# A change to a kernel

A Trainium2 kernel in raw Bass. Each change is traced through the code before it is run; then its result is given, and at the end why.

## The inputs

The reference program's inputs, by name, type and shape:

~~~text
x: float32 [32, 56, 128]
ctx_1024: float32 [32, 1500, 128]
mask_BxSxS2_bk1: bool [32, 56, 1500]
g_xattn: float32 [2]
g_ffn: float32 [2]
L0_xattn_Wq: float32 [128, 128]
L0_xattn_Wk: float32 [128, 128]
L0_xattn_Wv: float32 [128, 128]
L0_xattn_Wp: float32 [128, 128]
L0_xattn_bp: float32 [128]
L0_xattn_lq1: float32 [4]
L0_xattn_lk1: float32 [4]
L0_xattn_lq2: float32 [4]
L0_xattn_lk2: float32 [4]
L0_xattn_subln_w: float32 [8]
L0_ffn_router_w: float32 [8, 128]
L0_ffn_router_b: float32 [8]
L0_ffn_w_up: float32 [8, 256, 128]
L0_ffn_w_down: float32 [8, 128, 256]
L0_ffn_shared_w_up: float32 [1, 256, 128]
L0_ffn_shared_w_down: float32 [1, 128, 256]
L1_xattn_Wq: float32 [128, 128]
L1_xattn_bq: float32 [128]
L1_xattn_Wk: float32 [128, 128]
L1_xattn_bk: float32 [128]
L1_xattn_Wv: float32 [128, 128]
L1_xattn_bv: float32 [128]
L1_xattn_Wo: float32 [128, 128]
L1_xattn_bo: float32 [128]
L1_ffn_w12: float32 [8, 512, 128]
L1_ffn_w3: float32 [8, 128, 256]
L1_ffn_gate_w: float32 [8, 128]
~~~

## The kernel

This version passes the check below. Parts that the changes do not touch are left out, as marked.

~~~python
import math
from contextlib import ExitStack
import numpy as np
import concourse.bass as bass
from concourse import mybir
F32 = mybir.dt.float32
F16 = mybir.dt.float16
U8 = mybir.dt.uint8
ALU = mybir.AluOpType
ACT = mybir.ActivationFunctionType
AX = mybir.AxisListType
B, SQ, D, SK = 32, 56, 128, 1500
TOKENS = B * SQ
TT = 2 * SQ
NTT = TOKENS // TT
CH = 4
NCH = NTT // CH
CW = CH * TT
VH, VD = 16, 8
KT = 125
NKT = SK // KT
THIRD = 4
NTHIRD = NKT // THIRD
TK = THIRD * KT
NE = 8
FF = 256
EPS = 1e-5
# ... lines 28 to 31 left out
SLOTS = 3
# ... lines 33 to 35 left out
        self.heads, self.hd = heads, hd
        self.group_dims = group_dims
        self.groups = D // group_dims
        self.group_heads = group_dims // hd
        self.group_cols = self.group_heads * SQ
        self.masked = masked
# ... lines 42 to 48 left out
        self.pieces = self.pair_tiles * NTHIRD
        self.o_cols = self.cols // 4
        self.uses_f = 2
L0 = Layer("L0", 32, 4, 32, False)
L1 = Layer("L1", 16, 8, 16, True)
def at_least(eng, sem, value):
    if isinstance(value, int) and value <= 0:
        return
    eng.wait_ge(sem, value)
def build(nc, a, out):
    ctx = ExitStack()
    with ctx:
        def sb(name, shape, dt=F32):
            return ctx.enter_context(nc.sbuf_tensor(name, shape, dt))
        def sem(name):
            return ctx.enter_context(nc.semaphore(name))
        score_ps = [ctx.enter_context(nc.psum_tensor(f"score_ps{i}", [128, 2, 512], F32)) for i in range(2)]
        max_ps = [ctx.enter_context(nc.psum_tensor(f"max_ps{i}", [128, 512], F32)) for i in range(2)]
        acc_ps = ctx.enter_context(nc.psum_tensor("acc_ps", [128, 512], F32))
        spare_ps = ctx.enter_context(nc.psum_tensor("spare_ps", [128, 512], F32))
        bank = [score_ps[0][:, 0, :], score_ps[0][:, 1, :], score_ps[1][:, 0, :], score_ps[1][:, 1, :],
                max_ps[0][:, :], max_ps[1][:, :], acc_ps[:, :], spare_ps[:, :]]
        X = sb("X", [TT, NTT, D])
# ... lines 72 to 74 left out
        neg_half = sb("neg_half", [128, 64])
        tg = sb("tg", [128, 4])
        lam = sb("lam", [SQ, 16])
        keep = sb("keep", [TT, NTT])
        small = {n: sb(n, s) for n, s in (
# ... lines 80 to 86 stand in the diff
        qstack = [sb(f"qstack{i}", [128, L0.cols], F16) for i in range(SLOTS)]
        vext = [sb(f"vext{i}", [KT, NKT, VH // 2, 32]) for i in range(SLOTS)]
        probs = [sb(f"probs{i}", [KT, 2 * 896]) for i in range(2)]
        ctx_in = sb("ctx_in", [KT, NKT, D])
        ctxT = sb("ctxT", [128, SK])
# ... lines 92 to 105 stand in the diff
        rms = sb("rms", [SQ, 2, VH])
        attn_n = sb("attn_n", [SQ, VH, VD])
        s_in = sem("inputs_loaded")
        s_set = sem("vector_setup")
        s_tanh = sem("tanh_done")
# ... lines 111 to 127 left out
        with nc.Block() as block:
# ... lines 129 to 142 left out
            def _(dve):
# ... lines 144 to 153 left out
                for i in range(2):
                    link(nc.vector.tensor_scalar(small[f"WpT{i}"][:, :], small[f"WpT{i}"][:, :], tg[:, i:i + 1], None, ALU.mult))
                    link(nc.vector.tensor_scalar(small[f"bp{i}"][:, :], small[f"bp{i}"][:, :], tg[0:TT, i:i + 1], None, ALU.mult))
                    link(nc.vector.tensor_scalar(small[f"WkT{i}"][:, :], small[f"WkT{i}"][:, :], QK_UP, None, ALU.mult))
                link(nc.vector.tensor_scalar(small["bk1"][:, :], small["bk1"][:, :], QK_UP, None, ALU.mult))
            @block.scalar
            def _(act):
# ... lines 161 to 171 stand in the diff
        project(T, 0)
        normalise(T, "norm0f", None)
        feed_forward(T, 0)
        normalise(T, "norm1", 1)
        attend(T, L1)
# ... lines 177 to 185 left out
def apart(eng):
    eng.nop(nofuse=True)
def chain(eng, s):
    count = [0]
    def link(instruction):
        count[0] += 1
        instruction.then_inc(s, 1)
        eng.wait_ge(s, count[0])
# ... lines 194 to 202 left out
def normalise(T, tag, layer):
    nc, a, sem, bank = T["nc"], T["a"], T["sem"], T["bank"]
    X, XnT, ident, small = T["X"], T["XnT"], T["ident"], T["small"]
# ... lines 206 to 211 left out
    s_xn = sem(tag + "_normalised")
    s_xt = sem(tag + "_transposed")
    s_xnt = sem(tag + "_xnt_ready")
    s_qn = sem(tag + "_queries_projected")
    s_qs = sem(tag + "_queries_scaled")
# ... lines 217 to 233 stand in the diff
            def wide(v):
                return v.unsqueeze(2).to_broadcast([TT, CH, D])
            def first(c):
                x = X[:, CH * c:CH * c + CH, :]
                s = [st[:, k, CH * c:CH * c + CH] for k in range(6)]
# ... lines 239 to 256 left out
            if layer == 1:
# ... lines 258 to 261 left out
                for c in range(NCH):
                    dve.wait_ge(s_qn, c + 1)
                    dst = xn[:, CH * c:CH * c + CH, :]
                    ps = bank[4 + c][0:TT, :].rearrange("p (t d) -> p t d", t=CH)
                    bq = small["bq1"][:, :].unsqueeze(1).to_broadcast([TT, CH, D])
                    link(nc.vector.tensor_tensor(dst, ps, bq, ALU.add))
                    nc.vector.tensor_tensor(dst, dst, wide(keep[:, CH * c:CH * c + CH]), ALU.mult).then_inc(s_qs, 1)
# ... lines 269 to 275 stand in the diff
                pool.wait_ge(s_var, c + 1)
                nc.gpsimd.tensor_tensor(st[:, 4, CH * c:CH * c + CH], st[:, 3, CH * c:CH * c + CH],
                                        T["neg_half"][0:TT, 0:CH], ALU.pow).then_inc(s_rstd, 1)
        @block.tensor
        def _(pe):
            for c in range(NCH):
                pe.wait_ge(s_xn, c + 1)
                for t in range(CH):
                    last = nc.tensor.transpose(bank[c][:, TT * t:TT * t + TT], xn[:, CH * c + t, :], ident[0:TT, 0:TT])
# ... lines 285 to 287 left out
            for c in range(NCH):
                pe.wait_ge(s_xnt, c + 1)
                for t in range(CH):
                    last = nc.tensor.matmul(bank[4 + c][0:TT, D * t:D * t + D],
# ... lines 292 to 294 left out
            for c in range(NCH):
                pe.wait_ge(s_qs, c + 1)
                for t in range(CH):
                    last = nc.tensor.transpose(bank[c][:, TT * t:TT * t + TT], xn[:, CH * c + t, :], ident[0:TT, 0:TT])
                last.then_inc(s_qt, 1)
        @block.scalar
        def _(act):
# ... lines 302 to 306 left out
            if layer == 0:
                for c in range(NCH):
                    act.wait_ge(s_qn, c + 1)
                    nc.scalar.activation(xn[:, CH * c:CH * c + CH, :].rearrange("p t d -> p (t d)"), bank[4 + c][0:TT, :],
                                         ACT.Copy, scale=head_scale).then_inc(s_qs, 1)
            for c in range(NCH):
                act.wait_ge(s_qt, c + 1)
                nc.scalar.activation(T["qh"][:, CW * c:CW * c + CW], bank[c][:, 0:CW], ACT.Copy).then_inc(s_qh, 1)
def attend(T, L):
# ... lines 316 to 345 stand in the diff
    s_av = sem(L.name + "_weighted_values_done")
    s_piece = sem(L.name + "_max_scores_ready")
    s_red = sem(L.name + "_max_reduced")
    s_neg = sem(L.name + "_negative_max_ready")
# ... lines 350 to 367 stand in the diff
        return sorted(uses, key=lambda u: where[u])
    FULL = len(spare_uses(True, True, True))
    PROLOGUE = 2 * len(prep) + 1
    FIRST = PROLOGUE + len(prep) + 1
    LOOPS = (B - 5) // SLOTS
    class At:
        def __init__(self, j, c):
            self.j, self.c = j, c
            self.n = j * SLOTS + c
            self.slot = c % SLOTS
            self.turn = j + c // SLOTS
        def plus(self, d):
            return At(self.j, self.c + d)
    def iterations(eng, body, prologue=None, epilogue=None):
        if prologue:
            prologue()
        body(At(0, 0), PROLOGUE, spare_uses(False, True, True), False, True, True)
        with eng.Fori(0, LOOPS) as j:
            for c in range(1, 1 + SLOTS):
                at = At(j, c)
                body(at, (at.n - 1) * FULL + FIRST, spare_uses(True, True, True), True, True, True)
        before = FIRST + SLOTS * LOOPS * FULL
        for n in range(SLOTS * LOOPS + 1, B):
            has_m, has_p = n + 1 < B, n + 2 < B
            uses = spare_uses(True, has_m, has_p)
            body(At(0, n), before, uses, True, has_m, has_p)
            before += len(uses)
        if epilogue:
            epilogue(before)
    def copied_out(at, kind, i):
        p = at.plus(2)
        return {"T": (s_ctxT, NTHIRD * p.n + i + 1), "K": (s_kl, NTHIRD * p.n + i + 1),
                "V": (s_v, NTHIRD * p.n + i + 1), "M": (s_mr, at.n + 2),
# ... lines 401 to 411 stand in the diff
            for i in range(SLOTS):
                for g in range(NG):
                    sp.dma_start(kstack[i][R - 2:R, g, :], a["ones_rows"]).then_inc(s_const, 16)
                if L.masked:
                    for g in range(NG):
                        sp.dma_start(qstack[i][3 * GD:3 * GD + SQ, g, :], a["big_ident"]).then_inc(s_const, 16)
            sp.wait_ge(s_const, CONST)
            def load(at):
                sp.dma_start(ctx_in[:, :, :],
                             a["ctx"][bass.ds(at.n, 1), :, :].rearrange("b (p t) d -> (b p) t d", t=NKT)).then_inc(s_ctx, 16)
# ... lines 422 to 445 stand in the diff
                    row = L.score_rows + part
                    sp.dma_start(T["qstack"][at.slot][row:row + 1, 0:L.cols],
# ... lines 448 to 457 stand in the diff
                if has_p:
# ... lines 459 to 484 stand in the diff
                        pool.wait_ge(s_ks[prev.slot], K_INC * (prev.turn + 1))
                    apart(pool)
# ... lines 487 to 502 stand in the diff
            def use(at, kind, i, before):
                if before:
                    pe.wait_ge(*copied_out(*before))
                p = at.plus(2)
                if kind == "T":
                    if i == 0:
                        pe.wait_ge(s_ctx, 16 * (p.n + 1))
                    for t in range(THIRD):
                        last = nc.tensor.transpose(spare_ps[:, KT * t:KT * t + KT], ctx_in[:, THIRD * i + t, :], ident[0:KT, 0:KT])
# ... lines 512 to 515 left out
                if kind == "V":
                    for t in range(THIRD):
                        k = TK * i + KT * t
                        last = nc.tensor.matmul(spare_ps[0:KT, D * t:D * t + D], ctxT[:, k:k + KT], Wv[:, :], start=True, stop=True)
# ... lines 520 to 523 left out
                if kind == "F":
                    pe.wait_ge(s_os, at.n)
                    apart(pe)
                    for b in range(2 * S):
                        k = (i * 2 * S + b) * SQ
                        last = nc.tensor.transpose(spare_ps[0:SQ, 128 * b:128 * b + 128], out_sb[:, k:k + SQ], ident[:, :])
                    last.then_inc(s_ready, 1)
                if kind == "A":
                    pe.wait_ge(s_attn, at.n)
                    apart(pe)
                    nc.tensor.transpose(spare_ps[:, 0:SQ], attn_n[:, :, :].rearrange("q h d -> q (h d)"), ident[0:SQ, 0:SQ]).then_inc(s_ready, 1)
            def search(at, p):
                u, third = p // NTHIRD, p % NTHIRD
# ... lines 537 to 543 stand in the diff
                                 start=True, stop=True).then_inc(s_piece, 1)
            def scores(at, t, h):
                number = (at.n * NKT + t) * H + h
                at_least(pe, s_exp, number - 1)
                if t == 0 and h == 0:
                    pe.wait_ge(s_mrow[at.slot], M_INC * (at.turn + 1))
                buf = score_ps[number_parity(t, h)]
                for k in range(L.half_groups):
                    g = h * L.half_groups + k
                    per_bank = L.half_groups // 2
                    o = (k % per_bank) * GC
                    last = nc.tensor.matmul(buf[0:KT, k // per_bank, o:o + GC], kstack[at.slot][0:R, g, KT * t:KT * t + KT],
                                            qstack[at.slot][0:R, g, :], start=True, stop=True)
# ... lines 557 to 576 stand in the diff
                    for kind, i in prep:
                        use(At(0, n - 2), kind, i, before)
                        before = (At(0, n - 2), kind, i)
# ... lines 580 to 585 stand in the diff
                    nonlocal before
# ... lines 587 to 609 stand in the diff
                    before = (At(0, B), kind, i)
            iterations(pe, body, prologue, epilogue)
        @block.scalar
# ... lines 613 to 619 stand in the diff
                    nc.scalar.activation(ctxT[:, TK * i:TK * i + TK], spare_ps[:, 0:TK], ACT.Copy).then_inc(s_ctxT, 1)
                if kind == "K":
                    if i == 0 and not (isinstance(p.n, int) and p.n == 0):
                        prev = p.plus(-1)
                        act.wait_ge(s_ks[prev.slot], K_INC * (prev.turn + 1))
                    if L is L0:
                        nc.scalar.activation(khl[:, 0, TK * i:TK * i + TK], spare_ps[:, 0:TK], ACT.Copy).then_inc(s_kh, 1)
                    else:
                        nc.scalar.activation(khl[:, 0, TK * i:TK * i + TK], spare_ps[:, 0:TK], ACT.Identity,
                                             bias=small["bk1"][:, :]).then_inc(s_kh, 1)
                if kind == "V":
# ... lines 631 to 636 stand in the diff
                number = (at.n * NKT + t) * H + h
                act.wait_ge(s_scores, number + 1)
                if h == 0:
                    at_least(act, s_av, at.n * NKT + t - 1)
                nc.scalar.activation(probs[t % 2][:, 896 * h:896 * h + 896].rearrange("k (b c) -> k b c", b=2),
                                     score_ps[(t * H + h) % 2][0:KT, :, 0:448], ACT.Exp, scale=EXP_SCALE).then_inc(s_exp, 1)
# ... lines 643 to 645 left out
            def prologue():
# ... lines 647 to 651 left out
            def body(at, base, uses, has_f, has_m, has_p):
                for t in range(NKT):
# ... lines 654 to 658 left out
                        copy_output(at.n)
                    for kind, i, number in at_step(uses, base, t, 1):
                        drain(at, kind, i, number)
            def epilogue(before):
                copy_output(B)
# ... lines 664 to 676 stand in the diff
                    p = at.plus(2)
                    dve.wait_ge(s_kh, NTHIRD * p.n + i + 1)
                    if L is L0:
                        nc.vector.tensor_tensor(khl[:, 1, TK * i:TK * i + TK], spare_ps[:, 0:TK],
                                                khl[:, 0, TK * i:TK * i + TK], ALU.subtract).then_inc(s_kl, 1)
                    else:
                        nc.vector.scalar_tensor_tensor(khl[:, 1, TK * i:TK * i + TK], spare_ps[:, 0:TK], small["bk1"][:, :],
                                                       khl[:, 0, TK * i:TK * i + TK], ALU.add, ALU.subtract).then_inc(s_kl, 1)
                if kind == "M":
                    m = at.plus(1)
                    high, low = max_rows[0:L.pair_tiles, 0, :], max_rows[0:L.pair_tiles, 1, :]
                    nc.vector.tensor_scalar(high, spare_ps[0:L.pair_tiles, 0:TT], 1.0 / BIG, None, ALU.mult).then_inc(s_high, 1)
# ... lines 689 to 733 stand in the diff
                                     AX.X).then_inc(s_red, 1)
                if p == L.pieces - 1:
                    dve.wait_ge(s_red, (at.n + 1) * L.pieces)
                    nc.vector.tensor_reduce(neg_max[:, 0:L.pair_tiles], max_part[:, 0:L.pair_tiles, :], AX.X, ALU.max,
                                            negate=True).then_inc(s_neg, 1)
            def prologue():
                number = 0
                for n in range(2):
                    for kind, i in prep:
                        drain(At(0, n - 2), kind, i, number)
                        number += 1
# ... lines 745 to 768 stand in the diff
    s_x = sem(f"p{layer}_bias_added")
    with nc.Block() as block:
        @block.tensor
        def _(pe):
            for c in range(NCH):
                for t in range(CH):
                    k = CW * c + TT * t
                    last = nc.tensor.matmul(bank[c][0:TT, D * t:D * t + D], T["attnT"][:, k:k + TT], small[f"WpT{layer}"][:, :],
# ... lines 777 to 788 left out
def feed_forward(T, layer):
    nc, a, sem, bank, X, XnT, small = T["nc"], T["a"], T["sem"], T["bank"], T["X"], T["XnT"], T["small"]
# ... lines 791 to 794 left out
    UB = 2 if gated else 3
    DB = 2 if gated else 3
# ... lines 797 to 817 left out
    row = T["probs"][1][0:TT, :]
# ... lines 819 to 957 left out
def kernel(**inputs):
# ... lines 959 to 961 left out
    arrays = {
# ... lines 963 to 967 left out
        "subln": x["L0_xattn_subln_w"], "lq1": x["L0_xattn_lq1"], "lk1": x["L0_xattn_lk1"], "lq2": x["L0_xattn_lq2"],
        "lk2": x["L0_xattn_lk2"], "routerT0": x["L0_ffn_router_w"].T, "router_b": x["L0_ffn_router_b"],
        "routerT1": x["L1_ffn_gate_w"].T,
        "wup0": np.concatenate([x["L0_ffn_w_up"], x["L0_ffn_shared_w_up"]]).transpose(2, 0, 1),
        "wdn0": np.concatenate([x["L0_ffn_w_down"], x["L0_ffn_shared_w_down"]]).reshape(NE + 1, D, FF // 128, 128).transpose(3, 0, 2, 1),
# ... lines 973 to 980 stand in the diff
    }
    nc = bacc.Bacc("TRN2", target_bir_lowering=False, num_devices=1)
    feeds, aps = {}, {}
    for name, array in arrays.items():
# ... lines 985 to 991 left out
~~~

## The check

Each version is built for the chip and then run in the instruction-level simulator with its race detector on. The run must end, and the outputs must be finite and agree with the reference within bounds. A version can fail by a data race, a semaphore race, a deadlock, NaN or inf, wrong values, a read of memory that it has not written, or a refusal by the build. The simulator fills memory that was never written with NaN and refuses most reads of bytes that still belong to an earlier tile.

## Change 1, to the kernel above

~~~diff
--- before.py
+++ after.py
@@ -80,7 +80,7 @@
             ("WqT0", [128, D]), ("WkT0", [128, D]), ("WvT0", [128, D]), ("WpT0", [128, D]),
             ("WqT1", [128, D]), ("WkT1", [128, D]), ("WvT1", [128, D]), ("WpT1", [128, D]),
             ("bp0", [TT, D]), ("bp1", [TT, D]), ("bq1", [TT, D]), ("bv1", [SQ, D]), ("bk1", [128, 1]),
-            ("subln", [128, 1]), ("headsel0", [128, L0.group_heads]), ("headsel1", [128, L1.group_heads]),
+            ("subln", [128, 1]), ("headsel0", [3 * L0.group_dims, L0.group_heads]), ("headsel1", [3 * L1.group_dims, L1.group_heads]),
             ("routerT0", [128, NE]), ("routerT1", [128, NE]), ("router_b", [TT, NE]), ("desc", [TT, NE]))}
         ks_words = L1.groups * SK
         kstack = [sb(f"kstack{i}", [128, ks_words], F16) for i in range(SLOTS)]
@@ -92,14 +92,15 @@
         khl = sb("khl", [128, 2, SK], F16)
         qh = sb("qh", [128, TOKENS], F16)
         ql = sb("ql", [128, TOKENS], F16)
-        qblock = [sb(f"qblock{i}", [128, L0.group_cols], F16) for i in range(2)]
+        qrows = sb("qrows", [128, L1.groups, SQ], F16)
         mask_in = sb("mask_in", [SQ, SK], U8)
         mask_big = sb("mask_big", [SQ, SK], F16)
         out_sb = sb("out_sb", [128, L0.o_cols])
         max_part = sb("max_part", [TT, 16, NTHIRD])
         neg_max = sb("neg_max", [TT, 16])
         max_rows = sb("max_rows", [16, 2, TT], F16)
-        rden = sb("rden", [SQ, 2, 2, 4])
+        turned = sb("turned", [SQ, 2, 512])
+        rden = sb("rden", [SQ, 2, 4, 4])
         heads_out = sb("heads_out", [SQ, 2, VH, VD])
         attn = sb("attn", [SQ, VH, VD])
         attn_sq = sb("attn_sq", [SQ, VH, VD])
@@ -161,11 +162,13 @@
                 act.wait_ge(s_tanh, 1)
                 nc.scalar.activation(lam_s[:, 2:4], lam_s[:, 0:2], ACT.Exp).then_inc(s_tanh, 1)
                 nc.scalar.activation(tg[:, :], tg[:, :], ACT.Tanh).then_inc(s_tanh, 1)
-        T = dict(nc=nc, a=a, sem=sem, bank=bank, score_ps=score_ps, max_ps=max_ps, acc_ps=acc_ps, spare_ps=spare_ps,
+        q_dram = nc.dram_tensor("q_parts", (2, D, TOKENS), F16).ap()
+        k_dram = nc.dram_tensor("k_parts", (2, D, SK), F16).ap()
+        T = dict(nc=nc, a=a, q_dram=q_dram, k_dram=k_dram, sem=sem, bank=bank, score_ps=score_ps, max_ps=max_ps, acc_ps=acc_ps, spare_ps=spare_ps,
                  X=X, XnT=XnT, attnT=attnT, ident=ident, neg_half=neg_half, tg=tg, small=small, kstack=kstack,
                  qstack=qstack, vext=vext, probs=probs, ctx_in=ctx_in, ctxT=ctxT, khl=khl, qh=qh, ql=ql,
-                 qblock=qblock, mask_in=mask_in, mask_big=mask_big, out_sb=out_sb, max_part=max_part,
-                 neg_max=neg_max, max_rows=max_rows, rden=rden, heads_out=heads_out, attn=attn, attn_sq=attn_sq,
+                 qrows=qrows, mask_in=mask_in, mask_big=mask_big, out_sb=out_sb, max_part=max_part,
+                 neg_max=neg_max, max_rows=max_rows, turned=turned, rden=rden, heads_out=heads_out, attn=attn, attn_sq=attn_sq,
                  rms=rms, attn_n=attn_n, neg_lam=lam_s[:, 5:6], keep=keep, sb=sb, ctx=ctx)
         normalise(T, "norm0", 0)
         attend(T, L0)
@@ -217,17 +220,25 @@
     s_qt = sem(tag + "_queries_transposed")
     s_qh = sem(tag + "_query_high_ready")
     s_mask = sem(tag + "_mask_loaded")
+    s_ql = sem(tag + "_query_low_ready")
+    s_qd = sem(tag + "_queries_stored")
     head_scale = QK_UP * (L0.hd, L1.hd)[layer or 0] ** -0.5
     mask_row = T["kstack"][0][0:TT, :].bitcast(U8)
     MT = 4
     with nc.Block() as block:
-        if layer == 1:
+        if layer is not None:
             @block.sync
             def _(sp):
-                src = a["mask"].rearrange("(t p) k -> p t k", p=TT)
-                for c in range(NTT // MT):
-                    sp.dma_start(mask_row[:, c * MT * SK:(c + 1) * MT * SK].rearrange("p (t k) -> p t k", t=MT)
-                                 if c < 4 else None, src[:, MT * c:MT * c + MT, :]).then_inc(s_mask, 16)
+                if layer == 1:
+                    src = a["mask"].rearrange("(t p) k -> p t k", p=TT)
+                    for c in range(NTT // MT):
+                        sp.dma_start(mask_row[:, c * MT * SK:(c + 1) * MT * SK].rearrange("p (t k) -> p t k", t=MT),
+                                     src[:, MT * c:MT * c + MT, :]).then_inc(s_mask, 16)
+                sp.wait_ge(s_qh, NCH)
+                sp.dma_start(T["q_dram"][0, :, :], T["qh"][:, :]).then_inc(s_qd, 16)
+                sp.wait_ge(s_ql, NCH)
+                sp.dma_start(T["q_dram"][1, :, :], T["ql"][:, :]).then_inc(s_qd, 16)
+                sp.wait_ge(s_qd, 32)
         @block.vector
         def _(dve):
             link = chain(dve, sem(tag + "_chain"))
@@ -269,7 +280,7 @@
             for c in range(NCH):
                 dve.wait_ge(s_qh, c + 1)
                 nc.vector.tensor_tensor(T["ql"][:, CW * c:CW * c + CW], bank[c][:, 0:CW],
-                                        T["qh"][:, CW * c:CW * c + CW], ALU.subtract)
+                                        T["qh"][:, CW * c:CW * c + CW], ALU.subtract).then_inc(s_ql, 1)
         @block.gpsimd
         def _(pool):
             for c in range(NCH):
@@ -316,30 +327,32 @@
     nc, a, sem, ident, small = T["nc"], T["a"], T["sem"], T["ident"], T["small"]
     score_ps, max_ps, acc_ps, spare_ps = T["score_ps"], T["max_ps"], T["acc_ps"], T["spare_ps"]
     probs, ctx_in, ctxT, khl, vext = T["probs"], T["ctx_in"], T["ctxT"], T["khl"], T["vext"]
-    qblock, mask_in, mask_big, out_sb = T["qblock"], T["mask_in"], T["mask_big"], T["out_sb"]
+    qrows, mask_in, mask_big, out_sb = T["qrows"], T["mask_in"], T["mask_big"], T["out_sb"]
     max_part, neg_max, max_rows = T["max_part"], T["neg_max"], T["max_rows"]
-    rden, heads_out, attn, attn_sq, rms, attn_n = (T[k] for k in ("rden", "heads_out", "attn", "attn_sq", "rms", "attn_n"))
+    turned, rden, heads_out, attn, attn_sq, rms, attn_n = (T[k] for k in ("turned", "rden", "heads_out", "attn", "attn_sq", "rms", "attn_n"))
     layer = 0 if L is L0 else 1
     GD, NG, GC, H = L.group_dims, L.groups, L.group_cols, L.halves
     kstack = [T["kstack"][i][:, 0:NG * SK].rearrange("p (g k) -> p g k", g=NG) for i in range(SLOTS)]
     qstack = [T["qstack"][i][:, 0:L.cols].rearrange("p (g c) -> p g c", g=NG) for i in range(SLOTS)]
     Wk, Wv = small[f"WkT{layer}"], small[f"WvT{layer}"]
     R = L.rows
-    S = heads_sets = L.heads // VH
+    S = L.heads // VH
     s_const = sem(L.name + "_constant_rows")
     s_ctx = sem(L.name + "_context_loaded")
     s_mask = sem(L.name + "_mask_loaded")
     s_big = sem(L.name + "_mask_scaled")
     s_ks = [sem(f"{L.name}_kstack_filled{i}") for i in range(SLOTS)]
-    s_qs = [sem(f"{L.name}_qstack_filled{i}") for i in range(SLOTS)]
+    s_qr = sem(L.name + "_query_rows_loaded")
+    s_kd = sem(L.name + "_keys_stored")
     s_mrow = [sem(f"{L.name}_maximum_rows_filled{i}") for i in range(SLOTS)]
     s_ctxT = sem(L.name + "_ctxT_ready")
     s_kh = sem(L.name + "_key_high_ready")
     s_kl = sem(L.name + "_key_low_ready")
     s_v = sem(L.name + "_values_ready")
-    s_qb = sem(L.name + "_qblock_ready")
+    s_qs = sem(L.name + "_qstack_ready")
     s_ready = sem(L.name + "_spare_filled")
-    s_turned = sem(L.name + "_heads_normalised")
+    s_turned = sem(L.name + "_turned_output_ready")
+    s_rden = sem(L.name + "_reciprocals_ready")
     s_at = sem(L.name + "_attnT_ready")
     s_scores = sem(L.name + "_scores_ready")
     s_exp = sem(L.name + "_probs_ready")
@@ -350,18 +363,18 @@
     s_mr = sem(L.name + "_max_split")
     s_os = sem(L.name + "_output_copied")
     s_attn = sem(L.name + "_attention_normalised")
-    s_ms = sem(L.name + "_mean_square_ready")
-    s_rs = sem(L.name + "_rms_ready")
     CONST = 16 * SLOTS * NG * (2 if L.masked else 1)
-    K_INC = 16 * (3 * NG + (NG if L.masked else 0))
-    Q_INC = 16 * 3 * NG
+    K_INC = 16 * (3 + 1 if L.masked else 3 * NG)
+    Q_INC = 16 * 3
     M_INC = 32
     LAST = NKT - 1
     prep = [("T", 0), ("K", 0), ("T", 1), ("K", 1), ("T", 2), ("K", 2), ("V", 0), ("V", 1), ("V", 2)]
-    where = {("T", 0): (0, 0), ("K", 0): (0, 1), ("T", 1): (1, 0), ("K", 1): (1, 1), ("T", 2): (2, 0), ("K", 2): (2, 1),
-             ("F", 0): (3, 0), ("F", 1): (3, 1), ("V", 0): (4, 0), ("V", 1): (4, 1), ("V", 2): (5, 0), ("A", 0): (5, 1),
-             ("M", 0): (10 if H == 2 else 9, 0)}
-    per_step = 5 if H == 2 else 3
+    where = {("T", 0): (0, 0), ("K", 0): (1, 0), ("F", 0): (1, 1), ("T", 1): (2, 0), ("F", 1): (2, 1), ("K", 1): (3, 0),
+             ("T", 2): (4, 0), ("K", 2): (5, 0), ("V", 0): (6, 0), ("V", 1): (7, 0), ("V", 2): (8, 0), ("A", 0): (9, 0),
+             ("M", 0): (9, 1)}
+    per_step = L.pieces // NKT
+    AHEAD = 3
+    early = AHEAD * per_step
     turnaround = [("F", i) for i in range(L.uses_f)] + [("A", 0)]
     def spare_uses(has_f, has_m, has_p):
         uses = (prep if has_p else []) + (turnaround if has_f else []) + ([("M", 0)] if has_m else [])
@@ -401,11 +414,11 @@
                 "F": (s_turned, (at.n - 1) * L.uses_f + i + 1), "A": (s_at, at.n)}[kind]
     def at_step(uses, base, t, side):
         return [(kind, i, base + k) for k, (kind, i) in enumerate(uses) if where[kind, i] == (t, side)]
-    def pieces_of(t, part):
-        first = min(t * per_step, L.pieces)
-        last = min((t + 1) * per_step, L.pieces)
-        cut = min(first + (2 if H == 2 else 1), last)
-        return range(first, cut) if part == 0 else range(cut, last)
+    def searched(at, t, k):
+        if k >= per_step:
+            return []
+        d, p = (1, early + t * per_step + k) if t < NKT - AHEAD else (2, (t - NKT + AHEAD) * per_step + k)
+        return [] if isinstance(at.n, int) and at.n + d >= B else [(at.plus(d), p)]
     with nc.Block() as block:
         @block.sync
         def _(sp):
@@ -422,24 +435,29 @@
                 if L.masked:
                     at_least(sp, s_big, at.n)
                     sp.dma_start(mask_in[:, :], a["mask"][bass.ds(at.n * SQ, SQ), :]).then_inc(s_mask, 16)
-            def fill_q(at):
-                sp.wait_ge(s_qb, at.n + 1)
+            def load_q(at):
+                at_least(sp, s_qs, at.n)
                 apart(sp)
-                at_least(sp, s_scores, (at.n - 2) * NKT * H)
-                for g in range(NG):
-                    for row, part in ((0, 0), (GD, 1), (2 * GD, 0)):
-                        sp.dma_start(qstack[at.slot][row:row + GD, g, :],
-                                     qblock[part][GD * g:GD * g + GD, 0:GC]).then_inc(s_qs[at.slot], 16)
+                for row, part in ((0, 0), (GD, 1), (2 * GD, 0)):
+                    sp.dma_start(qrows[row:row + GD, 0:NG, :],
+                                 T["q_dram"][part, :, bass.ds(at.n * SQ, SQ)].rearrange("(g r) q -> r g q", g=NG)).then_inc(s_qr, 16)
             def fill_k(at):
                 sp.wait_ge(s_kl, NTHIRD * (at.n + 1))
-                for g in range(NG):
+                if L.masked:
+                    apart(sp)
+                    sp.dma_start(T["k_dram"].rearrange("a p k -> p a k"), khl[:, :, :]).then_inc(s_kd, 16)
+                    sp.wait_ge(s_kd, 16 * (at.n + 1))
+                    for row, part in ((0, 0), (GD, 0), (2 * GD, 1)):
+                        sp.dma_start(kstack[at.slot][row:row + GD, :, :],
+                                     T["k_dram"][part, :, :].rearrange("(g r) k -> r g k", g=NG)).then_inc(s_ks[at.slot], 16)
+                for g in range(0 if L.masked else NG):
                     for row, part in ((0, 0), (GD, 0), (2 * GD, 1)):
                         sp.dma_start(kstack[at.slot][row:row + GD, g, :],
                                      khl[GD * g:GD * g + GD, part, :]).then_inc(s_ks[at.slot], 16)
                 if L.masked:
                     sp.wait_ge(s_big, at.n + 1)
-                    for g in range(NG):
-                        sp.dma_start(kstack[at.slot][3 * GD:3 * GD + SQ, g, :], mask_big[:, :]).then_inc(s_ks[at.slot], 16)
+                    sp.dma_start(kstack[at.slot][3 * GD:3 * GD + SQ, :, :],
+                                 mask_big[:, :].unsqueeze(1).to_broadcast([SQ, NG, SK])).then_inc(s_ks[at.slot], 16)
             def fill_m(at):
                 sp.wait_ge(s_mr, at.n + 1)
                 for part in range(2):
@@ -448,10 +466,11 @@
                                  max_rows[0:L.pair_tiles, part, :]).then_inc(s_mrow[at.slot], 16)
             def prologue():
                 load(At(0, 0))
+                load_q(At(0, 0))
                 for n in range(2):
                     sp.wait_ge(s_ctxT, NTHIRD * (n + 1))
                     load(At(0, n + 1))
-                    fill_q(At(0, n))
+                    load_q(At(0, n + 1))
                     fill_k(At(0, n))
                 fill_m(At(0, 0))
             def body(at, base, uses, has_f, has_m, has_p):
@@ -459,26 +478,28 @@
                     sp.wait_ge(s_ctxT, NTHIRD * (at.n + 3))
                     if not (isinstance(at.n, int) and at.n + 3 >= B):
                         load(at.plus(3))
-                    fill_q(at.plus(2))
                     fill_k(at.plus(2))
+                    if not (isinstance(at.n, int) and at.n + 3 >= B):
+                        load_q(at.plus(3))
                 if has_m:
                     fill_m(at.plus(1))
             iterations(sp, body, prologue)
+        s_chain = sem(L.name + "_normalisation_chain")
+        s_high = sem(L.name + "_max_high_ready")
+        LINKS = 2 * S + (8 if L is L0 else 0)
+        def turned_view(x, h):
+            return turned[:, :, 0:256 * S].rearrange("q i (s a j e) -> q i s a j e", s=S, a=2, j=4)[:, :, x, h, :, :]
         @block.gpsimd
         def _(pool):
             sel = small[f"headsel{layer}"]
             def prepare(at):
                 prev = at.plus(-1)
-                if not (isinstance(at.n, int) and at.n == 0):
-                    pool.wait_ge(s_qs[prev.slot], Q_INC * (prev.turn + 1))
-                apart(pool)
-                for part, src in enumerate((T["qh"], T["ql"])):
-                    q = src[:, bass.ds(at.n * SQ, SQ)]
-                    last = nc.gpsimd.tensor_tensor(
-                        qblock[part][:, 0:GC].rearrange("p (h q) -> p h q", q=SQ),
-                        q.unsqueeze(1).to_broadcast([128, L.group_heads, SQ]),
-                        sel[:, :].unsqueeze(2).to_broadcast([128, L.group_heads, SQ]), ALU.mult)
-                last.then_inc(s_qb, 1)
+                pool.wait_ge(s_qr, Q_INC * (at.n + 1))
+                at_least(pool, s_scores, (at.n - 2) * NKT * H)
+                nc.gpsimd.tensor_tensor(
+                    qstack[at.slot][0:3 * GD, :, :].rearrange("r g (h q) -> r g h q", q=SQ),
+                    qrows[0:3 * GD, 0:NG, :].unsqueeze(2).to_broadcast([3 * GD, NG, L.group_heads, SQ]),
+                    sel[:, :].unsqueeze(1).unsqueeze(3).to_broadcast([3 * GD, NG, L.group_heads, SQ]), ALU.mult).then_inc(s_qs, 1)
                 if L.masked:
                     pool.wait_ge(s_mask, 16 * (at.n + 1))
                     if not (isinstance(at.n, int) and at.n == 0):
@@ -487,16 +508,43 @@
                     nc.gpsimd.tensor_scalar(mask_big[:, :].rearrange("q (t p) -> q t p", t=NKT),
                                             mask_in[:, :].rearrange("q (p t) -> q t p", t=NKT),
                                             -BIG, None, ALU.mult).then_inc(s_big, 1)
-            def rms_power(n):
+            def finish(n):
+                count = [0]
+                def link(instruction):
+                    count[0] += 1
+                    instruction.then_inc(s_chain, 1)
+                    pool.wait_ge(s_chain, (n - 1) * LINKS + count[0])
+                pool.wait_ge(s_rden, n * 2)
+                for h in range(2):
+                    for x in range(S):
+                        ins = nc.gpsimd.tensor_tensor(
+                            heads_out[:, x, :, :].rearrange("q (i j a) d -> q i j a d", i=2, a=2)[:, :, :, h, :],
+                            turned_view(x, h)[:, :, :, 16 * h:16 * h + VD],
+                            rden[:, h, 0:2 * S, :].rearrange("q (i s) j -> q i s j", i=2)[:, :, x, :].unsqueeze(3).to_broadcast([SQ, 2, 4, VD]),
+                            ALU.mult)
+                        link(ins)
                 if L is L0:
-                    pool.wait_ge(s_ms, n)
-                    nc.gpsimd.tensor_tensor(rms[:, 1, :], rms[:, 0, :], T["neg_half"][0:SQ, 0:VH], ALU.pow).then_inc(s_rs, 1)
+                    apart(pool)
+                    link(nc.gpsimd.tensor_scalar(attn[:, :, :], heads_out[:, 1, :, :], T["neg_lam"], None, ALU.mult))
+                    link(nc.gpsimd.tensor_tensor(attn[:, :, :], attn[:, :, :], heads_out[:, 0, :, :], ALU.add))
+                    link(nc.gpsimd.tensor_tensor(attn_sq[:, :, :], attn[:, :, :], attn[:, :, :], ALU.mult))
+                    for w in (4, 2, 1):
+                        link(nc.gpsimd.tensor_tensor(attn_sq[:, :, 0:w], attn_sq[:, :, 0:w], attn_sq[:, :, w:2 * w], ALU.add))
+                    apart(pool)
+                    link(nc.gpsimd.tensor_scalar(rms[:, 0, :], attn_sq[:, :, 0], 1.0 / VD, EPS, ALU.mult, ALU.add))
+                    link(nc.gpsimd.tensor_tensor(rms[:, 1, :], rms[:, 0, :], T["neg_half"][0:SQ, 0:VH], ALU.pow))
+                    nc.gpsimd.tensor_tensor(attn_n[:, :, :], attn[:, :, :], rms[:, 1, :].unsqueeze(2).to_broadcast([SQ, VH, VD]),
+                                            ALU.mult).then_inc(s_attn, 1)
+                else:
+                    nc.gpsimd.tensor_tensor(attn_n[:, :, :].rearrange("q h d -> q (h d)"),
+                                            heads_out[:, 0, :, :].rearrange("q h d -> q (h d)"),
+                                            small["bv1"][:, :], ALU.add).then_inc(s_attn, 1)
             def body(at, base, uses, has_f, has_m, has_p):
                 if has_p:
                     prepare(at.plus(2))
                 if has_f:
-                    rms_power(at.n)
-            iterations(pool, body, lambda: (prepare(At(0, 0)), prepare(At(0, 1))), lambda before: rms_power(B))
+                    finish(at.n)
+            iterations(pool, body, lambda: (prepare(At(0, 0)), prepare(At(0, 1))), lambda before: finish(B))
         @block.tensor
         def _(pe):
             pe.wait_ge(s_const, CONST)
@@ -537,7 +585,7 @@
                 g = u * TT // GC
                 if p == 0:
                     pe.wait_ge(s_ks[at.slot], K_INC * (at.turn + 1))
-                    pe.wait_ge(s_qs[at.slot], Q_INC * (at.turn + 1))
+                    pe.wait_ge(s_qs, at.n + 1)
                 at_least(pe, s_red, at.n * L.pieces + p - 1)
                 nc.tensor.matmul(max_ps[p % 2][0:TT, 0:TK], T["qstack"][at.slot][0:L.score_rows, TT * u:TT * u + TT],
                                  kstack[at.slot][0:L.score_rows, g, TK * third:TK * third + TK],
@@ -557,20 +605,21 @@
                 last.then_inc(s_scores, 1)
             def number_parity(t, h):
                 return (t * H + h) % 2
-            def weigh(at, t):
-                pe.wait_ge(s_exp, (at.n * NKT + t + 1) * H)
-                if t == 0:
-                    at_least(pe, s_os, at.n)
-                    pe.wait_ge(s_v, NTHIRD * (at.n + 1))
-                for i in range(2):
-                    for j in range(4):
-                        u = 4 * i + j
-                        moving = probs[t % 2][:, 0:S * 896].rearrange("k (s c) -> k s c", s=S)[:, :, TT * u:TT * u + TT]
-                        last = nc.tensor.matmul(
-                            acc_ps[32 * j:32 * j + 32, TT * S * i:TT * S * (i + 1)].rearrange("p (s c) -> p s c", s=S),
-                            vext[at.slot][:, t, u, :], moving, start=(t == 0 and i == 0), stop=(t == LAST),
-                            skip_group_check=True)
-                last.then_inc(s_av, 1)
+            def weigh(at, t, i):
+                if i == 0:
+                    pe.wait_ge(s_exp, (at.n * NKT + t + 1) * H)
+                    if t == 0:
+                        at_least(pe, s_os, at.n)
+                        pe.wait_ge(s_v, NTHIRD * (at.n + 1))
+                for j in range(4):
+                    u = 4 * i + j
+                    moving = probs[t % 2][:, 0:S * 896].rearrange("k (s c) -> k s c", s=S)[:, :, TT * u:TT * u + TT]
+                    last = nc.tensor.matmul(
+                        acc_ps[32 * j:32 * j + 32, TT * S * i:TT * S * (i + 1)].rearrange("p (s c) -> p s c", s=S),
+                        vext[at.slot][:, t, u, :], moving, start=(t == 0 and i == 0), stop=(t == LAST),
+                        skip_group_check=True)
+                if i == 1:
+                    last.then_inc(s_av, 1)
             def prologue():
                 before = None
                 for n in range(2):
@@ -580,6 +629,8 @@
                 for p in range(L.pieces):
                     search(At(0, 0), p)
                 use(At(0, -1), "M", 0, before)
+                for p in range(early):
+                    search(At(0, 1), p)
             def body(at, base, uses, has_f, has_m, has_p):
                 before = (at.plus(-1), "M", 0)
                 def step_uses(t, side):
@@ -587,23 +638,25 @@
                     for kind, i, _ in at_step(uses, base, t, side):
                         use(at, kind, i, before)
                         before = (at, kind, i)
+                def step_search(t, k):
+                    for ahead, p in searched(at, t, k):
+                        search(ahead, p)
                 for t in range(NKT):
                     step_uses(t, 0)
                     for h in range(H):
                         scores(at, t, h)
-                        if h == 0 and has_m:
-                            for p in pieces_of(t, 0):
-                                search(at.plus(1), p)
-                    if t:
-                        weigh(at, t - 1)
-                    elif has_f:
-                        weigh(at.plus(-1), LAST)
-                    if has_m:
-                        for p in pieces_of(t, 1):
-                            search(at.plus(1), p)
-                    step_uses(t, 1)
+                        step_search(t, h)
+                    for i in range(2):
+                        if t:
+                            weigh(at, t - 1, i)
+                        elif has_f:
+                            weigh(at.plus(-1), LAST, i)
+                        if i == 0:
+                            step_uses(t, 1)
+                        step_search(t, H + i)
             def epilogue(base):
-                weigh(At(0, B - 1), LAST)
+                for i in range(2):
+                    weigh(At(0, B - 1), LAST, i)
                 before = (At(0, B - 1), "A", 0)
                 for kind, i in turnaround:
                     use(At(0, B), kind, i, before)
@@ -613,7 +666,7 @@
         def _(act):
             def drain(at, kind, i, number):
                 p = at.plus(2)
-                if kind in "MF":
+                if kind == "M":
                     return
                 act.wait_ge(s_ready, number + 1)
                 if kind == "T":
@@ -631,6 +684,10 @@
                     nc.scalar.activation(
                         vext[p.slot][:, THIRD * i:THIRD * i + THIRD, :, :].rearrange("k t u (a e) -> k t (u a) e", a=2)[:, :, :, 0:VD],
                         spare_ps[0:KT, :].rearrange("k (t h d) -> k t h d", t=THIRD, d=VD), ACT.Copy).then_inc(s_v, 1)
+                if kind == "F":
+                    if i == 0 and not (isinstance(at.n, int) and at.n == 1):
+                        act.wait_ge(s_attn, at.n - 1)
+                    nc.scalar.activation(turned[:, i, 0:256 * S], spare_ps[0:SQ, 0:256 * S], ACT.Copy).then_inc(s_turned, 1)
                 if kind == "A":
                     nc.scalar.activation(T["attnT"][:, bass.ds((at.n - 1) * SQ, SQ)], spare_ps[:, 0:SQ], ACT.Copy).then_inc(s_at, 1)
             def exps(at, t, h):
@@ -664,13 +721,10 @@
                 for k, (kind, i) in enumerate(turnaround):
                     drain(At(0, B), kind, i, before + k)
             iterations(act, body, prologue, epilogue)
-        s_chain = sem(L.name + "_normalisation_chain")
-        s_high = sem(L.name + "_max_high_ready")
-        LINKS = L.uses_f * 3 + (3 if L is L0 else 0)
         @block.vector
         def _(dve):
             def drain(at, kind, i, number):
-                if kind in "TVA":
+                if kind in "TVAF":
                     return
                 dve.wait_ge(s_ready, number + 1)
                 if kind == "K":
@@ -689,45 +743,12 @@
                     dve.wait_ge(s_high, m.n + 1)
                     nc.vector.scalar_tensor_tensor(low, high, -BIG, spare_ps[0:L.pair_tiles, 0:TT],
                                                    ALU.mult, ALU.add).then_inc(s_mr, 1)
-                if kind == "F":
-                    link = linked(at)
-                    turned = spare_ps[0:SQ, 0:256 * S].rearrange("q (s a j e) -> q s a j e", s=S, a=2, j=4)
-                    for h in range(2):
-                        link(nc.vector.reciprocal(rden[:, h, 0:S, :], turned[:, :, h, :, 16 * h + VD]))
-                    for h in range(2):
-                        last = nc.vector.tensor_tensor(
-                            heads_out[:, 0:S, :, :].rearrange("q s (i j a) d -> q s i j a d", i=2, a=2)[:, :, i, :, h, :],
-                            turned[:, :, h, :, 16 * h:16 * h + VD],
-                            rden[:, h, 0:S, :].unsqueeze(3).to_broadcast([SQ, S, 4, VD]), ALU.mult)
-                        if h == 0:
-                            link(last)
-                    last.then_inc(s_turned, 1)
-                    if i == L.uses_f - 1:
-                        dve.wait_ge(s_turned, at.n * L.uses_f)
-                        if L is L0:
-                            link(nc.vector.scalar_tensor_tensor(attn[:, :, :], heads_out[:, 1, :, :], T["neg_lam"],
-                                                                heads_out[:, 0, :, :], ALU.mult, ALU.add))
-                            link(nc.vector.tensor_tensor(attn_sq[:, :, :], attn[:, :, :], attn[:, :, :], ALU.mult))
-                            link(nc.vector.reduce_sum(rms[:, 0, :], attn_sq[:, :, :], AX.X))
-                            nc.vector.tensor_scalar(rms[:, 0, :], rms[:, 0, :], 1.0 / VD, EPS, ALU.mult, ALU.add).then_inc(s_ms, 1)
-            links = {}
-            def linked(at):
-                if links.get("at") is not at:
-                    links.update(at=at, count=0)
-                def link(instruction):
-                    links["count"] += 1
-                    instruction.then_inc(s_chain, 1)
-                    dve.wait_ge(s_chain, (at.n - 1) * LINKS + links["count"])
-                return link
-            def finish(at):
-                if L is L0:
-                    dve.wait_ge(s_rs, at.n)
-                    nc.vector.tensor_tensor(attn_n[:, :, :], attn[:, :, :], rms[:, 1, :].unsqueeze(2).to_broadcast([SQ, VH, VD]),
-                                            ALU.mult).then_inc(s_attn, 1)
-                else:
-                    nc.vector.tensor_tensor(attn_n[:, :, :].rearrange("q h d -> q (h d)"),
-                                            heads_out[:, 0, :, :].rearrange("q h d -> q (h d)"),
-                                            small["bv1"][:, :], ALU.add).then_inc(s_attn, 1)
+            def reciprocals(n):
+                dve.wait_ge(s_turned, n * L.uses_f)
+                for h in range(2):
+                    t5 = turned[:, :, 0:256 * S].rearrange("q i (s a j e) -> q i s a j e", s=S, a=2, j=4)
+                    nc.vector.reciprocal(rden[:, h, 0:2 * S, :].rearrange("q (i s) j -> q i s j", i=2),
+                                         t5[:, :, :, h, :, 16 * h + VD]).then_inc(s_rden, 1)
             def reduce_piece(at, p):
                 dve.wait_ge(s_piece, at.n * L.pieces + p + 1)
                 nc.vector.reduce_max(max_part[:, p // NTHIRD, p % NTHIRD:p % NTHIRD + 1], max_ps[p % 2][0:TT, 0:TK],
@@ -745,24 +766,21 @@
                 for p in range(L.pieces):
                     reduce_piece(At(0, 0), p)
                 drain(At(0, -1), "M", 0, number)
+                for p in range(early):
+                    reduce_piece(At(0, 1), p)
             def body(at, base, uses, has_f, has_m, has_p):
                 for t in range(NKT):
                     for kind, i, number in at_step(uses, base, t, 0):
                         drain(at, kind, i, number)
-                    if has_m:
-                        for p in (*pieces_of(t, 0), *pieces_of(t, 1)):
-                            reduce_piece(at.plus(1), p)
-                    if t == where["A", 0][0] and has_f:
-                        finish(at)
-                    for kind, i, number in at_step(uses, base, t, 1):
-                        drain(at, kind, i, number)
-            def epilogue(before):
-                for k, (kind, i) in enumerate(turnaround):
-                    if kind == "A":
-                        finish(At(0, B))
-                    drain(last_at, kind, i, before + k)
-            last_at = At(0, B)
-            iterations(dve, body, prologue, epilogue)
+                    for k in range(H + 2):
+                        if k == H:
+                            for kind, i, number in at_step(uses, base, t, 1):
+                                drain(at, kind, i, number)
+                            if t == where["F", 1][0] + 1 and has_f:
+                                reciprocals(at.n)
+                        for ahead, p in searched(at, t, k):
+                            reduce_piece(ahead, p)
+            iterations(dve, body, prologue, lambda before: reciprocals(B))
 def project(T, layer):
     nc, sem, bank, X, small = T["nc"], T["sem"], T["bank"], T["X"], T["small"]
     s_ps = sem(f"p{layer}_projected")
@@ -973,8 +991,8 @@
         "wup1": x["L1_ffn_w12"].transpose(2, 0, 1),
         "wdn1": x["L1_ffn_w3"].reshape(NE, D, FF // 128, 128).transpose(3, 0, 2, 1),
         "ident": np.eye(128, dtype=np.float32),
-        "headsel0": (np.arange(D)[:, None] // L0.hd % L0.group_heads == np.arange(L0.group_heads)).astype(np.float32),
-        "headsel1": (np.arange(D)[:, None] // L1.hd % L1.group_heads == np.arange(L1.group_heads)).astype(np.float32),
+        **{f"headsel{i}": np.tile(np.arange(L.group_dims)[:, None] // L.hd == np.arange(L.group_heads), (3, 1)).astype(np.float32)
+           for i, L in enumerate((L0, L1))},
         "ones_rows": np.repeat(np.array([[BIG], [1.0]], np.float16), SK, axis=1),
         "big_ident": np.tile(np.eye(SQ) * BIG, L1.group_heads).astype(np.float16),
         "desc": np.arange(NE, 0, -1).astype(np.float32),
~~~

### Trace

1. Inventory in diff order.
- `headsel0/1` shrink to [96, 8] and [48, 2].
- `qblock` goes. `qrows` [128, 8, 56] F16 and `turned` [56, 2, 512] F32 are new, and `rden` doubles.
- `q_dram` and `k_dram` are new.
- normalise: SP stores qh and ql to DRAM (`s_ql`, `s_qd`).
- attend: new `s_qr`, `s_kd`, `s_qs`, `s_rden`; new K_INC and Q_INC; new `where`; `searched` replaces `pieces_of`.
- SP: `load_q` replaces `fill_q`, and `fill_k` goes through DRAM when masked.
- Pool: `prepare` writes qstack, and `finish` does the normalisation.
- PE: `weigh` is split by i, and searches run up to two items ahead.
- ACT drains F into `turned`.
- DVE keeps the reductions and reciprocals.
- Host: headsel is tiled three times.

2. Constants. NKT=12, NTHIRD=3, B=32. L0: NG=4, GC=448, H=2, S=2, 16 pair tiles, 48 pieces, per_step=4, early=12. L1: NG=8, GC=112, H=1, S=1, 24 pieces, per_step=2, early=6. K_INC parses as `16*(4 if masked else 3*NG)`: L1 64, matching three key DMAs plus one mask DMA; L0 192, matching 12 DMAs. Q_INC=48 matches the three `load_q` DMAs.

3. Query path. Can `load_q(n)` overwrite qrows while Pool reads it? It waits `s_qs >= n`, so `prepare(n-1)` is complete. That same wait keeps two batches from sharing `s_qr`: batch n starts only after Pool saw 48*n. The DRAM source is written in normalise, where SP ends with `sp.wait_ge(s_qd, 32)`, after `s_qh` and `s_ql` both reach NCH. The view `(g r) q -> r g q` puts group g's row r at qrows[row+r, g], and the tiled headsel selects r//hd. The product has three free dims (g, h, q) and all operands start at partition 0 in SBUF, which GpSimd may access. Only rows 0:3*GD and groups 0:NG are read, and all of them are loaded.

4. qstack reuse. `prepare(n)` waits `s_scores >= (n-2)*NKT*H`, so scores 0..n-3 are finished. Slot n%3 was last read by scores(n-3), whose searches precede it on PE. The maximum rows and `big_ident` rows lie above 3*GD.

5. kstack reuse. `fill_q` carried the `s_scores` wait just before `fill_k`, and that wait has left SP. Does anything still protect slot m%3 from scores(m-3)? `fill_k(m)` waits `s_kl >= 3(m+1)`. DVE gives that after `s_kh`, and ACT gives `s_kh` in body m-2, after its exps of item m-3 had waited on every one of those `s_scores`. DVE had likewise waited on `s_piece` for that item's searches. The order therefore survives through explicit waits.

6. k_dram reuse. Write n+1 needs `s_kl` of n+1. ACT's first K drain for it waits `s_ks[prev.slot]`, so the three reads of k_dram for n have landed. The read of k_dram within one item waits `s_kd >= 16*(n+1)`. mask_big is still guarded by Pool's `s_ks[prev.slot]` wait.

7. Prologue by hand, L1.
- SP: load(0), load_q(0). Pool prepare(0) gives s_qs=1 and s_big=1.
- SP sees s_ctxT 3, issues load(1), passes s_qs>=1, load_q(1), fill_k(0).
- Pool prepare(1) needs s_qr 96, s_mask 32 and s_ks[0] 64, all issued.
- SP: ctxT 6, load(2) on s_big 2, load_q(2) on s_qs 2, fill_k(1), fill_m(0).
- PE's early search(1,0) needs s_ks[1] and s_qs 2, both supplied. No cycle arises.

8. Middle body n. SP load(n+3) needs s_big n+3 from prepare(n+2), whose inputs were issued in body n-1. fill_k(n+2) comes before fill_m(n+1), so PE's search(n+2,0) at t=9 is fed before M at (9,1). A at (9,0) needs s_attn n. DVE's reciprocals run at t=3 after F1 at (2,1), then Pool's `finish(n)`. Of the scores, Pool's preceding prepare depends only on those up to n-1. ACT's F0 waits s_attn n-1, already required by A(n-1).

9. Search order. L0, t=0..8 gives pieces 12..47 of n+1; t=9..11 gives 0..11 of n+2. L1 gives 6..23, then 0..5, with k=2 dropped. PE places `step_uses(t,1)` between k=H-1 and k=H, and DVE drains at `k == H`, so they match. max_ps parity continues because 48 and 24 are even. For n=30, targets of 32 return []; n=31 gives none. The symbolic loop reaches n=27, inside range.

10. max_part. neg_max(n+1) reads all of it at t=8, and reduce_piece(n+2,0) at t=9 rewrites [0,0] before M. The search waits on `s_red`, not `s_neg`. Is that write unordered? Both are DVE instructions. The Trainium skill's pages give strict FIFO issue with a pipeline drain between ops, and its page on the Vector engine warns of same-engine read-after-write; this is write-after-read, with an `s_piece` wait between. The earlier op consumes its inputs before the later one's result reaches the output. neg_max itself is rewritten only a whole body later, after M. It remains the thinnest ordering in the change.

11. Spare bank. Order is T0,K0,F0,T1,F1,K1,T2,K2,V0..2,A,M. F1 waits s_ctxT of T1 before K1 uses that third. F0 waits s_kl of K0. T1 waits s_turned of F0, now incremented by ACT. F0 follows `weigh(at,0,0)`, which already waited `s_os >= n`. ACT's `copy_output` sits before its side-1 drains; its exact step is in left-out lines, but PE's wait requires it by step 1.

12. acc_ps. `start` remains on t=0, i=0, in each j quadrant. The i=1 matmuls use other columns with bits clear, so they overwrite. The PSUM page's one-`first_mm` idiom is kept. `s_av` fires only at i=1, so probs and acc readers see both halves.

13. finish. LINKS: L0 4+8=12 (scale, add, square, three folds, mean, pow); L1 2. turned views are [56,2,4,8], rden and heads_out the same, with three free dims and matching i,j,a order. The folds at w=4,2,1 read disjoint columns. turned is rewritten only after s_attn n-1; rden follows through s_turned. attn_n is rewritten only after s_rden, behind PE's A(n-1) via s_ready.

14. Space: +4096 +896 -1792 +64 = +3264 bytes per partition. The total cannot be formed, since several allocations are left out. The `if c < 4 else None` removal changes nothing: NTT//MT = 4.

15. Weighing. No step ended in a certain fault. The riskiest new access is the early rewrite of max_part, resting on DVE order. The removed kstack wait is replaced by the `s_kl` chain, whose ACT part passes `act.wait_ge(s_scores, number + 1)`. The version is expected to pass, with residual risk of a reported race or of unseen space.

Verdict before the run: it passes the check (chance of passing: 73 in 100).

### Result

The version failed with a data race.

~~~text
RaceCondition: Single-core race (core 0)
WRITE(max_part) without proper synchronization with prior op READ(max_part) which is DVE instruction #154, but this WRITE is only synchronized with DVE instructions through #153.
Prior Instruction I-5643 : DVE TensorReduce wait:S[L0_max_reduced]>=96 out=[dt.float32@neg_max_set:[[16, 112], [1, 16]]] in=[dt.float32@max_part_set:[[48, 112], [3, 16], [1, 3]]] op=AluOpType.max axis=AxisListType.X negate=True  update:S[L0_negative_max_ready]++1
Current Instruction I-5645 : DVE TensorReduce wait:S[L0_max_scores_ready]>=97 out=[dt.float32@max_part_set:[[48, 112], [1, 1]]] in=[dt.float32@max_ps0_set:[[512, 112], [1, 500]]] op=AluOpType.max axis=AxisListType.X  update:S[L0_max_reduced]++1
~~~

## Trying a fix

Step 10 names this pair but wrongly lets DVE queue order settle it. I-5643 is the `neg_max` reduction of item 1 in L0: its wait is (1+1)*48 = 96 on `s_red`. I-5645 waits for 2*48+0+1 = 97 on `s_piece`, so it is item 2, piece 0, at t=9, and rewrites `max_part[0,0]`. DVE has waited only for the 96 piece reductions, through #153, never for #154. Before the change, the M drain, which waits on PE's transpose of `neg_max`, stood between the two. The `searched` loop now runs the early pieces before M at (9,1). A repair can make DVE wait for the old reduction's completion. `s_neg` carries it, one count per item, and `reduce_piece` serves both layers and the prologue.

~~~diff
--- before.py
+++ after.py
@@ -751,4 +751,6 @@
                                          t5[:, :, :, h, :, 16 * h + VD]).then_inc(s_rden, 1)
             def reduce_piece(at, p):
+                if p == 0:
+                    at_least(dve, s_neg, at.n)
                 dve.wait_ge(s_piece, at.n * L.pieces + p + 1)
                 nc.vector.reduce_max(max_part[:, p // NTHIRD, p % NTHIRD:p % NTHIRD + 1], max_ps[p % 2][0:TT, 0:TK],
~~~

Before piece 0 of item m, the reductions of items 0 to m-1 have given `s_neg` exactly m, so the wait orders every later `max_part` write behind the last read. All those increments precede it on DVE, so no deadlock can form, and item 0 skips it. No memory is added. The remaining risk is a second race hidden behind this one, in the Pool normalisation or the DRAM path, or a fault resting on left-out lines. Chance of passing: 82 in 100.

The patched version passed the check.

The pass confirms that waiting for `s_neg` before piece 0 removes the report (no chip run). It cures the fault and keeps every early search. A wait for `s_neg` in PE's `search`, not run here, would order the pair through `s_piece`, so the wait need not be DVE's own. Not all early pieces run "before M": DVE drains M at `k == H`, so L0 has two before it, L1 one. "PE's transpose of `neg_max`" as M's use guesses at left-out lines.

## Why change 1 failed

The rule behind the message: a DVE read that no wait or explicit drain covers does not count as finished when a later DVE instruction writes those bytes. In the passing kernel the next item's first piece came a body later, after the M drain, whose `s_ready` wait likely carried this order (PE's M lines are left out). What the Vector page measures as stale is a same-engine read-after-write; this pair is a write-after-read, and no chip run here shows whether it does harm.

The trace in hindsight. Step 10 found the exact pair and stated that the search "waits on `s_red`, not `s_neg`". It then let the pair pass on "strict FIFO issue with a pipeline drain between ops" and on the claim that "The earlier op consumes its inputs before the later one's result reaches the output".

Neither is a wait for the reduction's completion, which is what the check asks for. The same Vector page says that a next op that is not held starts earlier; both reductions start at partition 0 in every operand, so by its model the second need not be held. The "`s_piece` wait between" orders nothing about the reduction, since that search needed only `s_red` 95.

The code showed the rule at hand: `dve.wait_ge(s_red, (at.n + 1) * L.pieces)` stands between same-engine operations on `max_part`, and `link` waits after each instruction. Step 15 then said that no step ended in a certain fault, while naming this same place as the riskiest access. Step 9's piece order, on which the case turns, holds.

To carry over. When work for a later item is moved ahead of a handshake, check whether that handshake was the only wait ordering a same-engine read before the buffer's next write. A wait whose semaphore chain stops one instruction short does not replace it.
